# A change to a kernel

A Trainium2 kernel in raw Bass. Each change is traced through the code before it is run; then its result is given, and at the end why.

## The inputs

From the reference program:

~~~python
kernel_name = 'mk_adj_preln_d4_adj_r2_88bc3b'
~~~

The reference program's inputs, by name, type and shape:

~~~text
x: float32 [1354, 512]
adj: float32 [1354, 1354]
L1_gnn_adj_scaling_factor: float32 []
L1_gnn_weight: float32 [512, 512]
L1_gnn_wgt_alpha: float32 []
L1_gnn_act_alpha: float32 []
L1_gnn_act_alpha2: float32 []
L2_gnn_W1: float32 [512, 64]
L2_gnn_W2: float32 [64, 64]
L2_gnn_W3: float32 [512, 64]
L2_gnn_U1_0: float32 [512, 512]
L2_gnn_U1_1: float32 [512, 512]
L2_gnn_U2_0: float32 [512, 512]
L2_gnn_U2_1: float32 [512, 512]
L2_gnn_gamma: float32 [512]
L2_gnn_beta: float32 [512]
L3_gnn_W: float32 [8, 512, 64]
L3_gnn_a1: float32 [8, 64]
L3_gnn_a2: float32 [8, 64]
L3_gnn_W1: float32 [256, 512]
L3_gnn_b1: float32 [256]
L3_gnn_W2: float32 [128, 256]
L3_gnn_b2: float32 [128]
L3_gnn_W3: float32 [256, 128]
L3_gnn_b3: float32 [256]
L3_gnn_W4: float32 [512, 256]
L3_gnn_b4: float32 [512]
~~~

## The kernel

This version passes the check below. Parts that the changes do not touch are left out, as marked.

~~~python
import concourse.bass as bass
from concourse import mybir
F32 = mybir.dt.float32
BF16 = mybir.dt.bfloat16
ALU = mybir.AluOpType
ACT = mybir.ActivationFunctionType
AX_X = mybir.AxisListType.X
N, D, P = 1354, 512, 128
NT = -(-N // P)
NP = NT * P
DC = D // P
HEADS, HD, ATTN = 8, 64, 64
CHUNKS = [(0, 512), (512, 1024), (1024, N)]
MAGIC = 1.5 * 2.0 ** 23
ACT_LEVELS = 15.0
WGT_LEVELS = 7.0
LEAD_ROWS = ((range(0, 2), range(9, NT)),) * 2
OWN_ROWS = range(2, 9)
FIRST_PICK = 16
# ... lines 20 to 26 stand in the diff
    sem_names = """
        const_id0 const_ready x_in scal_in w_in attn_w_in wsum_ready wtot_done wsq_ready wtot2_done
        w12_done w12_kept sqrt_in sqrt_out link row0_in row1_in deg_done rsum_done l0_product
        l0_scaled l0_half at0_in at1_in p1_product p1_added a_high a_rest a_mid a_low p2_product
        p2_added p3_product p3_added p4_product p4_added q_a q_b xi_ready xi_turned xi_copied
        sup_done sup_a sup_b sup_c q_ready q_staged logits nmax exp_done pt_turned pt_copied
        att_done ln_stats ln_affine ln_tile pads_ready h3_ready h3_turned h3_copied g0_done g1_done qk_done
        g0_kept g1_kept xa_ready xa_turned xa_copied xu_done xu_kept g2_done qk2_done qk2_kept
        search_e search_s own_mid ctl lead_mid verdict lead_moved tally act_sum rk_ready g2_kept
        z_added qk_kept u_in x_spilled pick0 pick1 pick2 pick3 keep_ready gam_in beta_in x_beta
        x3_ready x_back h4_ready h4_turned h4_copied wh_done wh_kept wa_done wa_kept scores_done scores_kept mask_sign
        ed_turned ed_row wcat_in mask_done rows_out db0_in db1_in dmax_step dmax_kept ab_ready
        ab_turned ab_rows ab_out ab0_in ab1_in wh_staged low_ready t_ready t_own p_exp t_masked
        t_masked_own p_used h0_ready h1_ready head_kept sums_out sums_in inverses inv_in ev_b ev_c ev_exp enc_ready mlp_in
        o1_done o1_kept o2_done o2_kept o3_done o3_kept y4_done out_a out_ready out_stored
    """.split()
    S = {n: nc.alloc_semaphore(n) for n in sem_names}
    stage = {i: nc.alloc_semaphore(f"stage{i}_ended") for i in (10,)}
    WORDS = 53208
    arena = nc.alloc_sbuf_tensor("arena", [P, WORDS], F32)
# ... lines 47 to 53 left out
    def nodes(off):
        return view(off, NT * D).rearrange("p (t d) -> p t d", d=D)
    oF = [region(NT * D) for _ in range(4)]
    F = [nodes(o) for o in oF]
# ... lines 58 to 62 left out
    U = view(oU, 2 * DC * D).rearrange("p (u c d) -> p u c d", u=2, c=DC)
# ... lines 64 to 69 left out
    oXA = region(2 * D)
    XA = [view(oXA + b * D, D) for b in range(2)]
    oHT = region(2 * D)
    HT = [view(oHT + b * D, D) for b in range(2)]
# ... lines 74 to 76 left out
    scratch1 = view(oHT + D, N // 2).bitcast(BF16)
# ... lines 78 to 85 left out
    (deg, dinv, rsum, rinv, lna, lnb, rad, root, nmax, Zs, tau, lo, hi, Fm, mid, ge, kept, rk) = cols
# ... lines 87 to 93 left out
    bound, signs, base = deg, rsum, rad
    def bank(i, w=512):
        return ps[:, i * 512:i * 512 + w]
    wq = view(oF[3], 1024).bitcast(BF16).rearrange("p (c d) -> p c d", d=D)
# ... lines 98 to 103 left out
    w1t = view(oF[1], D)[0:ATTN, :]
    w2 = view(oF[1] + D, ATTN)[0:ATTN, :]
    stats = view(oQS, 6 * NT).rearrange("p (t s) -> p t s", s=6)
    lt = [view(oQS + 80 + i * NT, NT) for i in range(4)]
    A_PARTS = [[view(oE + (3 * i + b) * NP // 2, NP // 2).bitcast(BF16) for b in range(3)] for i in range(3)]
    a_left = view(oE + 9 * NP // 2, NP)
    q16 = view(oE + 11 * NP // 2, NT * D // 2).bitcast(BF16).rearrange("p (t d) -> p t d", d=D)
    mean_var = view(oQS + 80, 2 * NT).rearrange("p (t j) -> p t j", j=2)
# ... lines 112 to 118 left out
    gamma_b = view(oU + 2048, D)
    beta_b = view(oHT, D)
    Wa = view(oU + 2560, DC * 16).rearrange("p (c j) -> p c j", j=16)
    mask_raw = [QKT, view(oU + 2624, NP)]
    WT = view(oF[2], DC * D).rearrange("p (q d) -> p q d", d=D)
    a_heads = view(oF[2] + DC * D, 4 * DC).rearrange("p (q s u) -> p q s u", s=2, u=2)
    Wcat = view(oU, 2048).rearrange("p (c d) -> p c d", d=D)
# ... lines 126 to 161 left out
    def tiles(body, after_two=None):
        def run(e):
            body(0, 0, 0)
            body(1, 1, 0)
            if after_two:
                after_two()
            with e.Fori(1, NT // 2) as p:
                body(2 * p, 0, p)
                body(2 * p + 1, 1, p)
            body(NT - 1, 0, NT // 2)
# ... lines 172 to 186 left out
    def col(c, t):
        return c[:, bass.ds(t, 1)]
# ... lines 189 to 205 left out
    MOVES = TRIALS - PAIR
    block = nc.Block()
    with block:
        @block.sync
        def _(e):
            def at_block(t, b):
                e.dma_start(ST[b], ins["adjT_blocks"][bass.ds(t, 1), :, :].rearrange("o p n -> (o p) n")).then_inc(S[f"at{b}_in"], 16)
            def split_block(t):
                if t >= 2:
                    e.wait_ge(S["a_rest"], t - 1)
                e.dma_start(PT[t % 2], ins["adjT_blocks"][t:t + 1, :, :].rearrange("o p n -> (o p) n")).then_inc(S[f"row{t % 2}_in"], 16)
            def load_at_blocks(used, first=0):
                for t in range(first, NT):
                    two_back(e, S[used], t)
                    at_block(t, t % 2)
# ... lines 221 to 235 stand in the diff
            e.wait_ge(S["rsum_done"], NT)
            for t in range(NT):
                two_back(e, S["p1_product"], t)
                at_block(t, t % 2)
                if t == 1:
                    split_block(0)
                    split_block(1)
                if t in BLOCKS_AT:
                    split_block(2 + BLOCKS_AT.index(t))
            e.wait_ge(S["q_a"], 1)
            e.dma_start(U[:, 0], ins["L2_gnn_U1_0"].rearrange("(c p) d -> p c d", p=P)).then_inc(S["u_in"], 16)
            e.dma_start(U[:, 1], ins["L2_gnn_U1_1"].rearrange("(c p) d -> p c d", p=P)).then_inc(S["u_in"], 16)
            e.wait_ge(S["p1_product"], NT)
            at_block(0, 0)
# ... lines 250 to 257 left out
            e.dma_start(U[:, 0], ins["L2_gnn_U2_0"].rearrange("(c p) d -> p c d", p=P)).then_inc(S["u_in"], 16)
            e.dma_start(U[:, 1], ins["L2_gnn_U2_1"].rearrange("(c p) d -> p c d", p=P)).then_inc(S["u_in"], 16)
# ... lines 260 to 263 left out
            e.dma_start(gamma_b, ins["gamma_b"]).then_inc(S["gam_in"], 16)
            e.dma_start(F[1], spill.rearrange("(t p) d -> p t d", p=P)).then_inc(S["x_back"], 16)
            e.wait_ge(S["p4_product"], NT)
            e.dma_start(WT, ins["WT"].rearrange("p (q d) -> p q d", d=D)).then_inc(S["wcat_in"], 16)
            e.dma_start(a_heads, ins["a_heads"].rearrange("p (q s u) -> p q s u", s=2, u=2)).then_inc(S["wcat_in"], 16)
            e.dma_start(Wcat, ins["Wcat"].rearrange("(c p) m -> p c m", p=P)).then_inc(S["wcat_in"], 16)
            for t in range(NT):
                two_back(e, S["mask_sign"], t)
                e.dma_start(mask_raw[t % 2], ins["adj_rows"][t * P:(t + 1) * P, :]).then_inc(S[f"row{t % 2}_in"], 16)
            e.wait_ge(S["pt_turned"], 2 * NT)
            def load_mask_t(t):
                if t >= 2:
                    e.wait_ge(S["mask_sign"], NT + t - 1)
                e.dma_start(PT[t % 2], ins["adjT_rows"][t * P:(t + 1) * P, :]).then_inc(S[f"row{t % 2}_in"], 16)
# ... lines 278 to 282 left out
            for b in range(2):
                e.dma_start(DB[b], rows_dram[b:b + 1, 0:N].to_broadcast([P, N])).then_inc(S[f"db{b}_in"], 16)
            for h in range(2, HEADS):
# ... lines 286 to 288 left out
                e.dma_start(DB[h % 2], rows_dram[h:h + 1, 0:N].to_broadcast([P, N])).then_inc(S[f"db{h % 2}_in"], 16)
# ... lines 290 to 292 left out
            def load_ab(h, b):
                for i in range(2):
                    e.dma_start(AB[b][i], rows_dram[bass.ds(h + 8 + 8 * i, 1), 0:N].to_broadcast([P, N])).then_inc(S[f"ab{b}_in"], 16)
# ... lines 296 to 319 left out
            e.dma_start(m1, ins["M1"].rearrange("(c p) m -> p c m", p=P)).then_inc(S["mlp_in"], 16)
            e.dma_start(m2, ins["M2"].rearrange("(c p) m -> p c m", p=P)).then_inc(S["mlp_in"], 16)
            e.dma_start(m3, ins["M3"]).then_inc(S["mlp_in"], 16)
            e.dma_start(m4, ins["M4"].rearrange("(c p) m -> p c m", p=P)).then_inc(S["mlp_in"], 16)
            e.dma_start(b4b, ins["b4_b"]).then_inc(S["mlp_in"], 16)
            e.dma_start(bcols[:, 0:5], ins["bcols"]).then_inc(S["mlp_in"], 16)
# ... lines 326 to 333 left out
        def _(e):
            e.memset(ident, 0.0).then_inc(S["const_id0"], 1)
            e.memset(identb, 0.0).then_inc(S["const_id0"], 1)
            e.memset(ones, 1.0).then_inc(S["const_id0"], 1)
            e.memset(far, FAR).then_inc(S["const_id0"], 1)
            e.wait_ge(S["const_id0"], 3)
            e.affine_select(out=ident, in_=ident, compare_op=ALU.not_equal, fill=1.0, base=0,
                            pattern=[[-1, P]], channel_multiplier=1).then_inc(S["const_ready"], 1)
            e.affine_select(out=identb, in_=identb, compare_op=ALU.not_equal, fill=1.0, base=0,
                            pattern=[[-1, P]], channel_multiplier=1).then_inc(S["const_ready"], 1)
            e.wait_ge(S["beta_in"], 16)
            for t in range(NT):
                e.wait_ge(S["h3_ready"], t + 1)
                e.tensor_tensor(out=F[0][:, t, :], in0=F[0][:, t, :], in1=beta_b, op=ALU.add).then_inc(S["x_beta"], 1)
            e.wait_ge(S["ln_tile"], 2 * NT)
# ... lines 349 to 356 left out
            for s in range(2):
                e.wait_ge(S["exp_done"], NT * (s + 1))
                for g, rows in enumerate(LEAD_ROWS[s]):
# ... lines 360 to 363 left out
                    for j in range(TRIALS):
# ... lines 365 to 367 left out
                        step(e.tensor_scalar(ge[:, c], signs[:, c], float(N), mid[:, c], ALU.add, ALU.mult))
                        e.tensor_scalar(Fm[:, c], ge[:, c], 0.5, tau[:, c], ALU.mult, ALU.add).then_inc(S["tally"], 1)
            end_stage(e, 10)
            e.memset(encT[:, :, N:NP], 0.0)
            e.memset(QKT[:, N:NP], 1.0).then_inc(S["pads_ready"], 1)
            for h in range(HEADS):
                for i, k in enumerate(BY_POOL):
                    e.wait_ge(S["t_ready"], h * len(BY_POOL) + (i + 1))
                    e.tensor_tensor(out=TP[k % 4], in0=TP[k % 4], in1=maskT[:, k, 0:N], op=ALU.add).then_inc(S["t_masked"], 1)
        @block.scalar
        def _(e):
            roots = [0]
            def root_of(width_, first=0):
                roots[0] += 1
                e.wait_ge(S["sqrt_in"], roots[0])
# ... lines 383 to 403 stand in the diff
                two_back(e, S["sup_done"], t)
                e.activation(XIT[t % 2], bank(2 + t % 2, 256).bitcast(BF16), ACT.Copy).then_inc(S["xi_copied"], 1)
            def split_high(t):
                e.wait_ge(S[f"row{t % 2}_in"], ROWS_IN[t % 2] + 16 * (t // 2 + 1))
                if t >= 3:
                    e.wait_ge(S["p2_product"], t - 2)
                e.activation(A_PARTS[0][t % 3], PT[t % 2], ACT.Copy).then_inc(S["a_high"], 1)
            def split_mid(t):
                e.wait_ge(S["a_rest"], t + 1)
                e.activation(A_PARTS[1][t % 3], a_left, ACT.Copy).then_inc(S["a_mid"], 1)
            def relu_of(t, done):
                e.activation(F[1][:, t, :], F[0][:, t, :], ACT.Relu, scale=col(lna, t), bias=col(lnb, t)).then_inc(S[done], 1)
            for t in range(NT):
                if t:
                    copy_xi(t - 1)
                root_of(1, t)
                if t in SPLIT_AT:
                    split_high(SPLIT_AT.index(t))
                e.wait_ge(S["ln_tile"], t + 1)
# ... lines 423 to 432 left out
            for t in range(NT):
                if t + 3 < NT:
                    split_high(t + 3)
                root_of(1, t)
                if t + 3 < NT:
                    split_mid(t + 3)
                e.wait_ge(S["ln_tile"], NT + t + 1)
# ... lines 440 to 451 left out
            def softmax(s):
                def body(t, b, p):
                    if not isinstance(t, int) or t < NT - 1:
                        stage_q(s, t + 1, 1 - b)
                    e.wait_ge(S["nmax"], NT * s + t + 1)
                    e.activation(E[:, t, :], ps[:, b * 1536:b * 1536 + N], ACT.Exp, bias=col(nmax, t), accum_out=col(Zs, t)).then_inc(S["exp_done"], 1)
                return body
            def above(s, g, j):
# ... lines 460 to 467 left out
                e.activation(ACT_SCRATCH[0], E[:, t, :], ACT.Sign, bias=mid[:, t:t + 1],
                             accum_out=signs[:, t:t + 1]).then_inc(S["act_sum"], 1)
            def excess(s, g, j):
# ... lines 471 to 474 left out
                e.activation(ACT_SCRATCH[1], E[:, t, :], ACT.Relu, bias=mid[:, t:t + 1],
                             accum_out=bound[:, t:t + 1]).then_inc(S["act_sum"], 1)
            def judge(s, g, j):
# ... lines 478 to 481 left out
                e.activation(ge[:, t:t + 1], bound[:, t:t + 1], ACT.Sign, scale=-1.0, bias=Fm[:, t:t + 1]).then_inc(S["verdict"], 1)
            def move(s, g, j):
                t = LEAD_ROWS[s][g][j % PAIR]
                e.wait_ge(S["verdict"], TRIALS * (2 * s + g) + j + 1)
                e.activation(mid[:, t:t + 1], ge[:, t:t + 1], ACT.Identity, scale=width(j // PAIR + 1),
                             bias=mid[:, t:t + 1]).then_inc(S["lead_moved"], 1)
# ... lines 488 to 505 left out
            def scaled(t):
# ... lines 507 to 510 left out
                e.activation(XA[t % 2], bank(6 + t % 2), ACT.Identity, scale=rk[:, t:t + 1]).then_inc(S["xa_ready"], 1)
# ... lines 512 to 573 left out
            def mask_signs(t):
                e.wait_ge(S[f"row{t % 2}_in"], ROWS_AGAIN[t % 2] + 16 * (t // 2 + 1))
                e.wait_ge(S["keep_ready"], NT + (704 * (t + 1) - 1) // N + 1)
                e.activation(mneg[:, t, :], mask_raw[t % 2], ACT.Sign).then_inc(S["mask_sign"], 1)
            def mask_far(t):
                e.wait_ge(S["mask_sign"], t + 1)
                e.activation(mneg[:, t, :], mneg[:, t, :], ACT.Identity, scale=-FAR, bias=far).then_inc(S["mask_done"], 1)
            def mask_t_signs(t):
                e.wait_ge(S[f"row{t % 2}_in"], ROWS_LAST[t % 2] + 16 * (t // 2 + 1))
                e.wait_ge(S["keep_ready"], 2 * NT)
                e.activation(maskT[:, t, :], PT[t % 2], ACT.Sign).then_inc(S["mask_sign"], 1)
            def mask_t_far(t):
                e.wait_ge(S["mask_sign"], NT + t + 1)
                e.activation(maskT[:, t, :], maskT[:, t, :], ACT.Identity, scale=-FAR, bias=far).then_inc(S["mask_done"], 1)
            def masks(first, last):
                mask_signs(first)
                for t in range(first + 1, last):
                    mask_signs(t)
# ... lines 592 to 598 stand in the diff
                e.wait_ge(S["h4_turned"], t + 1)
                e.activation(F[1][:, t, :], bank(t % 2), ACT.Copy).then_inc(S["h4_copied"], 1)
            def keep_scores(first, last):
                e.wait_ge(S["scores_done"], last)
                e.activation(both[:, first:last, :].rearrange("p t j -> p (t j)"), score_cols(first, last), ACT.Copy).then_inc(S["scores_kept"], 1)
            def keep_wh(t):
                e.wait_ge(S["wh_done"], t + 1)
                e.activation(Wh[:, t, :], bank(t % 2), ACT.Copy).then_inc(S["wh_kept"], 1)
            masks(0, 4)
            turned(1, 6)
            root_of(4, 0)
            masks(4, 7)
            turned(1, 7)
            masks(7, 10)
            turned(1, 8)
            root_of(4, 0)
            root_of(3, 4)
# ... lines 616 to 622 left out
            root_of(3, 4)
            root_of(2, 7)
            h4(1, 4, 7)
            root_of(2, 7)
            root_of(1, 9)
# ... lines 628 to 631 left out
            root_of(1, 9)
            keep_h4(7)
            root_of(1, 10)
            h4(3, 9, 10)
            keep_h4(8)
            root_of(1, 10)
# ... lines 638 to 655 left out
            def head(h):
# ... lines 657 to 660 left out
                for k in range(NT):
# ... lines 662 to 666 left out
                    e.activation(PP[k % 4], TP[k % 4], ACT.Exp, bias=ed2[:, k, h:h + 1]).then_inc(S["p_exp"], 1)
# ... lines 668 to 688 left out
            for m in range(2):
                e.wait_ge(S["o1_done"], m + 1)
                e.activation(o1T[:, m, :], ps[:, m * 1536:m * 1536 + NP], ACT.Relu, bias=bcols[:, m:m + 1]).then_inc(S["o1_kept"], 1)
            e.wait_ge(S["o2_done"], 1)
            e.activation(o2T, ps[:, 0:NP], ACT.Relu, bias=bcols[:, 2:3]).then_inc(S["o2_kept"], 1)
            for m in range(2):
                e.wait_ge(S["o3_done"], m + 1)
                off = (1 - m) * 1536
                e.activation(o3T[:, m, :], ps[:, off:off + NP], ACT.Relu, bias=bcols[:, 3 + m:4 + m]).then_inc(S["o3_kept"], 1)
        @block.vector
        def _(e):
            chain = [0]
            roots = [0]
            def link(ins_):
                chain[0] += 1
                ins_.then_inc(S["link"], 1)
                e.wait_ge(S["link"], chain[0])
            def ts(out_, in_, s1, s2, op0, op1=None):
                if op1 is None:
                    return e.tensor_scalar(out_, in_, s1, None, op0)
                return e.tensor_scalar(out_, in_, s1, s2, op0, op1)
            def inverse_root(w, dst, first=0):
                r, q = root[:, first:first + w], rad[:, first:first + w]
                roots[0] += 1
                e.wait_ge(S["sqrt_out"], roots[0])
                link(e.reciprocal(dst, r))
                link(e.tensor_tensor(out=dst, in0=dst, in1=q, op=ALU.mult))
                link(e.tensor_tensor(out=dst, in0=dst, in1=r, op=ALU.add))
                link(ts(dst, dst, 0.5, None, ALU.mult))
                link(e.reciprocal(dst, dst))
            def layer_norm_stats(src):
# ... lines 720 to 736 stand in the diff
                link(ts(w_cen, w_raw, small[:, 1:2], None, ALU.subtract))
                e.scalar_tensor_tensor(out=w_raw, in0=w_cen, scalar=1.0, in1=w_cen, op0=ALU.mult, op1=ALU.mult,
                                       accum_out=small[:, 2:3]).then_inc(S["wsq_ready"], 1)
            def weight_levels():
                e.wait_ge(S["wtot2_done"], 1)
                ts(rad[:, 0:1], bank(4, 1), 1.0 / (D * D - 1), None, ALU.mult).then_inc(S["sqrt_in"], 1)
                inverse_root(1, small[:, 3:4])
                e.wait_ge(S["scal_in"], 16)
                link(e.reciprocal(small[:, 4:8], scal[:, 0:4]))
                link(ts(w_cen, w_cen, small[:, 3:4], small[:, 5:6], ALU.mult, ALU.mult))
                link(ts(w_cen, w_cen, -1.0, 1.0, ALU.max, ALU.min))
                link(ts(w_cen, w_cen, WGT_LEVELS, MAGIC, ALU.mult, ALU.add))
                link(ts(wq.rearrange("p c d -> p (c d)"), w_cen, MAGIC, None, ALU.subtract))
                link(e.tensor_tensor(out=small[:, 8:9], in0=scal[:, 1:2], in1=scal[:, 2:3], op=ALU.mult))
                link(ts(small[:, 8:9], small[:, 8:9], 1.0 / (ACT_LEVELS * WGT_LEVELS), None, ALU.mult))
# ... lines 752 to 761 stand in the diff
                e.scalar_tensor_tensor(out=Smat[:, t, :], in0=ST[b], scalar=0.0, in1=PT[b], op0=ALU.add, op1=ALU.add,
                                       accum_out=col(deg, t)).then_inc(S["deg_done"], 1)
            def start_root(t):
                e.wait_ge(S["deg_done"], t + 1)
                link(ts(col(deg, t), col(deg, t), 0.5, 1.0, ALU.mult, ALU.add))
                e.tensor_scalar(col(rad, t), col(deg, t), 1e-30, None, ALU.max).then_inc(S["sqrt_in"], 1)
            def scale_h(t):
                inverse_root(1, col(dinv, t), t)
                link(e.scalar_tensor_tensor(out=col(dinv, t), in0=col(deg, t), scalar=0.0, in1=col(dinv, t), op0=ALU.is_gt, op1=ALU.mult))
# ... lines 771 to 779 stand in the diff
            link(ts(rinv, rsum, 1.0, 1e-12, ALU.add, ALU.max))
            link(e.reciprocal(rinv, rinv))
            e.wait_ge(S["w_in"], 16)
            e.tensor_reduce(out=small[:, 0:1], in_=w_raw, op=ALU.add, axis=AX_X).then_inc(S["wsum_ready"], 1)
            for t in range(NT):
                b = t % 2
                e.wait_ge(S["l0_product"], t + 1)
                if t >= 2:
                    e.wait_ge(S["l0_scaled"], t - 1)
                e.scalar_tensor_tensor(out=XA[b], in0=bank(t % 8), scalar=0.5, in1=F[1][:, t, :], op0=ALU.mult, op1=ALU.add).then_inc(S["l0_half"], 1)
                e.wait_ge(S["l0_half"], NT + t + 1)
                ts(F[2][:, t, :], XA[b], col(dinv, t), None, ALU.mult).then_inc(S["l0_scaled"], 1)
                if t == EARLY - 1:
# ... lines 793 to 809 stand in the diff
                    e.wait_ge(S["a_low"], t)
                e.tensor_tensor(out=a_left, in0=PT[t % 2], in1=A_PARTS[0][t % 3], op=ALU.subtract).then_inc(S["a_rest"], 1)
            def split_low(t):
                e.wait_ge(S["a_mid"], t + 1)
                if t >= 3:
                    e.wait_ge(S["p2_product"], t - 2)
                e.tensor_tensor(out=A_PARTS[2][t % 3], in0=a_left, in1=A_PARTS[1][t % 3], op=ALU.subtract).then_inc(S["a_low"], 1)
            def quantise_input(t):
                b = t % 2
                e.wait_ge(S["h1_ready"], t + 1)
                two_back(e, S["q_ready"], t)
                ts(QT[b], F[1][:, t, :], small[:, 6:7], 1.0, ALU.mult, ALU.min).then_inc(S["q_a"], 1)
                e.wait_ge(S["q_a"], t + 1)
                ts(SQ[b], QT[b], ACT_LEVELS, MAGIC, ALU.mult, ALU.add).then_inc(S["q_b"], 1)
                e.wait_ge(S["q_b"], t + 1)
                two_back(e, S["xi_turned"], t)
                ts(XI[b], SQ[b], MAGIC, None, ALU.subtract).then_inc(S["xi_ready"], 1)
            def quantise_support(t):
                b = t % 2
                e.wait_ge(S["sup_done"], t + 1)
                ts(QT[b], bank(4 + b), small[:, 8:9], 0.0, ALU.mult, ALU.max).then_inc(S["sup_a"], 1)
                e.wait_ge(S["sup_a"], t + 1)
                ts(SQ[b], QT[b], small[:, 7:8], 1.0, ALU.mult, ALU.min).then_inc(S["sup_b"], 1)
                e.wait_ge(S["sup_b"], t + 1)
                ts(QT[b], SQ[b], ACT_LEVELS, MAGIC, ALU.mult, ALU.add).then_inc(S["sup_c"], 1)
                e.wait_ge(S["sup_c"], t + 1)
                ts(q16[:, t, :], QT[b], MAGIC, None, ALU.subtract).then_inc(S["q_ready"], 1)
            for t in range(NT):
                e.wait_ge(S["p1_product"], t + 1)
                e.tensor_tensor(out=F[0][:, t, :], in0=bank(t % 2), in1=F[0][:, t, :], op=ALU.add).then_inc(S["p1_added"], 1)
                e.wait_ge(S["p1_added"], t + 1)
# ... lines 841 to 847 stand in the diff
                if t in SPLIT_AT:
                    split_low(SPLIT_AT.index(t))
            quantise_support(NT - 2)
            quantise_support(NT - 1)
            for t in range(NT):
                e.wait_ge(S["p2_product"], t + 1)
                e.scalar_tensor_tensor(out=F[0][:, t, :], in0=bank(6 + t % 2), scalar=small[:, 9:10], in1=F[0][:, t, :],
                                       op0=ALU.mult, op1=ALU.add).then_inc(S["p2_added"], 1)
                e.wait_ge(S["p2_added"], t + 1)
# ... lines 857 to 863 stand in the diff
                def body(t, b, p):
                    e.wait_ge(S["logits"], NT * s + t + 1)
                    e.tensor_reduce(out=col(nmax, t), in_=ps[:, b * 1536:b * 1536 + N], op=ALU.max, axis=AX_X, negate=True).then_inc(S["nmax"], 1)
                return body
            passes, mids = [0], [0]
            def halve(rows, r):
                own, cs, before = len(rows), slice(rows[0], rows[-1] + 1), passes[0]
                for j, t in enumerate(rows):
                    if passes[0] >= 2:
                        e.wait_ge(S["search_e"], passes[0] - 1)
                    e.scalar_tensor_tensor(out=OWN_SCRATCH[passes[0] % 2], in0=E[:, t, :], scalar=mid[:, t:t + 1], in1=E[:, t, :],
                                           op0=ALU.is_gt, op1=ALU.mult, accum_out=Fm[:, t:t + 1]).then_inc(S["search_e"], 1)
                    passes[0] += 1
                    if j == 0:
                        ts(base[:, cs], mid[:, cs], width(r + 1), None, ALU.subtract).then_inc(S["search_s"], 1)
# ... lines 879 to 882 left out
                e.scalar_tensor_tensor(out=mid[:, cs], in0=ge[:, cs], scalar=width(r), in1=base[:, cs],
                                       op0=ALU.mult, op1=ALU.add).then_inc(S["own_mid"], 1)
                e.wait_ge(S["own_mid"], mids[0])
            def begin_own(rows):
                cs = slice(rows[0], rows[-1] + 1)
                link(ts(tau[:, cs], Zs[:, cs], P_TOP, None, ALU.mult))
                link(e.memset(mid[:, cs], 0.5))
            def end_own(rows):
                cs = slice(rows[0], rows[-1] + 1)
                link(e.tensor_copy(lo[:, cs], mid[:, cs]))
                link(ts(hi[:, cs], mid[:, cs], 2.0 ** -ROUNDS, None, ALU.add))
            def end_lead(s, g):
                cs = slice(LEAD_ROWS[s][g][0], LEAD_ROWS[s][g][-1] + 1)
                e.wait_ge(S["verdict"], TRIALS * (2 * s + g + 1))
                link(ts(lo[:, cs], ge[:, cs], 0.0, 2.0 ** -ROUNDS, ALU.is_lt, ALU.mult))
                link(e.tensor_tensor(out=hi[:, cs], in0=lo[:, cs], in1=mid[:, cs], op=ALU.subtract))
                link(ts(lo[:, cs], hi[:, cs], 2.0 ** -ROUNDS, None, ALU.subtract))
            def add_p3(t):
                e.wait_ge(S["p3_product"], t + 1)
                e.wait_ge(S["g0_kept"], t + 1)
                e.scalar_tensor_tensor(out=F[2][:, t, :], in0=bank(6 + t % 2), scalar=rinv[:, t:t + 1], in1=F[2][:, t, :],
                                       op0=ALU.mult, op1=ALU.add).then_inc(S["p3_added"], 1)
            def add_p4(t):
                e.wait_ge(S["p4_product"], t + 1)
                e.wait_ge(S["xu_kept"], t + 1)
                e.scalar_tensor_tensor(out=F[0][:, t, :], in0=bank(6 + t % 2), scalar=rinv[:, t:t + 1], in1=F[0][:, t, :],
                                       op0=ALU.mult, op1=ALU.add).then_inc(S["p4_added"], 1)
            def add_attention(t):
                e.wait_ge(S["att_done"], NT + t + 1)
                e.wait_ge(S["rk_ready"], NT + t + 1)
                e.scalar_tensor_tensor(out=F[0][:, t, :], in0=bank(6 + t % 2), scalar=rk[:, t:t + 1], in1=F[0][:, t, :],
                                       op0=ALU.mult, op1=ALU.add).then_inc(S["z_added"], 1)
                e.wait_ge(S["z_added"], t + 1)
                layer_norm_stats(F[0])(t, t % 2, 0)
            def mark(ins_):
                chain[0] += 1
                ins_.then_inc(S["link"], 1)
            def variances(first, last):
                for t in range(first, last):
                    mark(e.bn_aggr(out=mean_var[:, t, :], in_=stats[:, t, :]))
                e.wait_ge(S["link"], chain[0])
                ts(rad[:, first:last], mean_var[:, first:last, 1], 0.25, 0.25 * EPS, ALU.mult, ALU.add).then_inc(S["sqrt_in"], 1)
            def inverse_deviations(first, last):
                r, q, dst = root[:, first:last], rad[:, first:last], lna[:, first:last]
                roots[0] += 1
                e.wait_ge(S["sqrt_out"], roots[0])
                link(e.reciprocal(dst, r))
                link(e.tensor_tensor(out=dst, in0=dst, in1=q, op=ALU.mult))
# ... lines 931 to 937 stand in the diff
                e.wait_ge(S["gam_in"], 16)
                for t in range(first, last):
                    mark(e.scalar_tensor_tensor(out=F[0][:, t, :], in0=F[0][:, t, :], scalar=mean_var[:, t, 0:1], in1=gamma_b,
                                                op0=ALU.subtract, op1=ALU.mult))
                e.wait_ge(S["link"], chain[0])
                e.wait_ge(S["x_back"], 16)
                for t in range(first, last):
                    e.scalar_tensor_tensor(out=F[0][:, t, :], in0=F[0][:, t, :], scalar=col(lna, t), in1=F[1][:, t, :],
                                           op0=ALU.mult, op1=ALU.add).then_inc(S["x3_ready"], 1)
            def x3_begin(first, last):
                e.wait_ge(S["x3_ready"], last)
                for t in range(first, last):
                    mark(e.bn_stats(out=stats[:, t, :], in_=F[0][:, t, :]))
                e.wait_ge(S["link"], chain[0])
                variances(first, last)
            def x3_end(first, last):
                inverse_deviations(first, last)
                e.scalar_tensor_tensor(out=lnb[:, first:last], in0=mean_var[:, first:last, 0], scalar=-1.0, in1=lna[:, first:last],
                                       op0=ALU.mult, op1=ALU.mult).then_inc(S["ln_affine"], 1)
            def select(s, t, b, in_bracket):
# ... lines 958 to 961 left out
                e.scalar_tensor_tensor(out=Pt, in0=Et, scalar=col(hi, t), in1=Et, op0=ALU.is_gt, op1=ALU.mult,
                                       accum_out=col(Fm, t)).then_inc(S["pick0"], 1)
                e.wait_ge(S["pick0"], n + 1)
                e.tensor_tensor(out=Rem[b], in0=col(tau, t), in1=col(Fm, t), op=ALU.subtract).then_inc(S["pick1"], 1)
                e.scalar_tensor_tensor(out=Et, in0=Et, scalar=col(lo, t), in1=Et, op0=in_bracket, op1=ALU.mult).then_inc(S["pick1"], 1)
                e.wait_ge(S["pick1"], 2 * n + 2)
                e.tensor_tensor_scan(sc[:, 1:N + 1], Et, Pt, 0.0, ALU.add, ALU.subtract).then_inc(S["pick2"], 1)
# ... lines 969 to 971 left out
                e.scalar_tensor_tensor(out=Pt, in0=Pt, scalar=1.0, in1=Et, op0=ALU.mult, op1=ALU.max,
                                       accum_out=col(kept, t)).then_inc(S["keep_ready"], 1)
                e.wait_ge(S["keep_ready"], n + 1)
                e.reciprocal(col(rk, t), col(kept, t)).then_inc(S["rk_ready"], 1)
# ... lines 976 to 1033 left out
            def dmax(b, h):
                for t in range(NT):
# ... lines 1036 to 1039 left out
                    e.tensor_tensor_reduce(out=junk[t % len(junk)], in0=DB[b], in1=mneg[:, t, 0:N], scale=1.0, scalar=4 * FAR,
                                           op0=ALU.add, op1=ALU.max, accum_out=Dst[b][:, t:t + 1]).then_inc(S["dmax_step"], 1)
# ... lines 1042 to 1044 left out
            for h in range(HEADS):
                e.wait_ge(S[f"db{h % 2}_in"], 16 * (h // 2 + 1))
# ... lines 1047 to 1052 left out
            link(e.tensor_tensor(out=c1, in0=Dm, in1=es, op=ALU.add))
            link(e.scalar_tensor_tensor(out=c2, in0=c1, scalar=ALPHA, in1=c1, op0=ALU.mult, op1=ALU.max))
            link(e.tensor_tensor(out=abc[:, :, 0:8], in0=es, in1=c2, op=ALU.subtract))
            link(e.scalar_tensor_tensor(out=abc[:, :, 8:16], in0=es, scalar=ALPHA, in1=c2, op0=ALU.mult, op1=ALU.subtract))
            link(ts(ed8, ed, 1.0 - ALPHA, None, ALU.mult))
            ts(ed2, ed, ALPHA, None, ALU.mult).then_inc(S["ab_ready"], 1)
# ... lines 1059 to 1062 left out
            def invert(pair):
                e.wait_ge(S["sums_in"], 16 * (pair + 1))
                e.reciprocal(by_node, by_node).then_inc(S["inverses"], 1)
# ... lines 1066 to 1069 left out
            def divide_last(pair):
                e.wait_ge(S["head_kept"], 12 * (pair + 1))
                e.reciprocal(sums, sums).then_inc(S["inverses"], 1)
# ... lines 1073 to 1075 left out
            def clip(pair):
# ... lines 1077 to 1079 left out
                ts(neg, heads2, 0.0, None, ALU.min).then_inc(S["ev_c"], 1)
            def elu(pair):
                e.wait_ge(S["ev_exp"], pair + 1)
                dst = encT[:, pair, 0:N]
                e.scalar_tensor_tensor(out=dst, in0=neg, scalar=-1.0, in1=heads2, op0=ALU.add, op1=ALU.max).then_inc(S["enc_ready"], 1)
            def head(h):
                b = h % 2
                e.wait_ge(S[f"ab{b}_in"], 32 * (h // 2 + 1))
# ... lines 1088 to 1091 left out
                for k in range(NT):
                    ring_free(e, S["p_exp"], h, k)
                    e.scalar_tensor_tensor(out=TP[k % 4], in0=AB[b][0], scalar=ed8[:, k, h:h + 1], in1=low,
                                           op0=ALU.add, op1=ALU.max).then_inc(S["t_own" if k in BY_VECTOR else "t_ready"], 1)
                    if k - 1 in BY_VECTOR:
# ... lines 1097 to 1099 left out
                        e.tensor_tensor(out=T, in0=T, in1=maskT[:, k - 1, 0:N], op=ALU.add).then_inc(S["t_masked_own"], 1)
# ... lines 1101 to 1108 left out
            def finish(t, b, p):
                e.wait_ge(S["y4_done"], t + 1)
                two_back(e, S["out_ready"], t)
                e.tensor_tensor(out=XA[b], in0=bank(6 + b), in1=b4b, op=ALU.add).then_inc(S["out_a"], 1)
                e.wait_ge(S["out_a"], t + 1)
                e.tensor_tensor(out=F[0][:, t, :], in0=XA[b], in1=F[0][:, t, :], op=ALU.add).then_inc(S["out_ready"], 1)
            tiles(finish)(e)
        @block.tensor
        def _(e):
            def product(acc, lhs, rhs, last_open=False):
                for k in range(NT):
                    last = e.matmul(acc, lhs[:, k, :], rhs[:, k, :], start=(k == 0), stop=(k == NT - 1 and not last_open))
                return last
            def adjacency_product(name, rhs, base_bank, loads_before, free, with_self):
                def body(t, b, p):
                    e.wait_ge(S[f"at{b}_in"], 16 * (loads_before[b] + p + 1))
                    two_back(e, S[free], t)
                    last = product(bank(base_bank + b), STk[b], rhs, with_self)
                    if with_self:
                        last = e.matmul(bank(base_bank + b), ident, rhs[:, t, :], start=False, stop=True)
                    last.then_inc(S[f"{name}_product"], 1)
                return body
            e.wait_ge(S["const_id0"], 3)
            e.wait_ge(S["const_ready"], 2)
            e.wait_ge(S["attn_w_in"], 48)
# ... lines 1134 to 1146 stand in the diff
                    e.wait_ge(S["l0_half"], NT + 4)
                    e.matmul(bank(3, 1), ones, small[:, 0:1], start=True, stop=True).then_inc(S["wtot_done"], 1)
                if t == EARLY + 1:
                    e.wait_ge(S["wsq_ready"], 1)
                    e.wait_ge(S["l0_half"], NT + 5)
                    e.matmul(bank(4, 1), ones, small[:, 2:3], start=True, stop=True).then_inc(S["wtot2_done"], 1)
            for t in range(EARLY, NT):
                if t >= 8:
                    e.wait_ge(S["l0_half"], NT + t - 7)
                for k in range(NT):
                    last = e.matmul(bank(t % 8), Smat[:, k, t * P:(t + 1) * P], F[1][:, k, :], start=(k == 0), stop=(k == NT - 1))
                last.then_inc(S["l0_product"], 1)
                sum_weights(t)
            e.wait_ge(S["l0_scaled"], NT)
            def turn_xi(t):
# ... lines 1162 to 1231 left out
            def logits(s):
                def body(t, b, p):
                    e.wait_ge(S["q_staged"], NT * s + t + 1)
                    two_back(e, S["exp_done"], t, NT * s)
                    for a, z in CHUNKS:
                        last = e.matmul(ps[:, b * 1536 + a:b * 1536 + z], QS[b], QKT[:, a:z], start=True, stop=True)
                    last.then_inc(S["logits"], 1)
                return body
# ... lines 1240 to 1408 left out
def kernel(**inputs):
# ... lines 1410 to 1423 left out
    arrays = {
# ... lines 1425 to 1434 left out
        "gamma_b": broad(g["L2_gnn_gamma"]), "beta_b": broad(g["L2_gnn_beta"]),
        "Wcat": np.ascontiguousarray(g["L3_gnn_W"].transpose(1, 0, 2)).reshape(D, HEADS * HD),
        "WT": np.ascontiguousarray(g["L3_gnn_W"].reshape(4, 2, D, HD).transpose(1, 3, 0, 2)).reshape(P, 4 * D),
# ... lines 1438 to 1445 left out
    ins = {n: nc.dram_tensor(n, a.shape, mb.dt.from_np(a.dtype), kind="ExternalInput").ap() for n, a in arrays.items()}
    out = nc.dram_tensor("out", [N, D], F32, kind="ExternalOutput").ap()
    spill = nc.dram_tensor("x_spill", [NP, D], F32, kind="Internal").ap()
    rows = nc.dram_tensor("score_rows", [24, NP], F32, kind="Internal").ap()
    build(nc, ins, out, spill, rows)
    r = run(nc, [arrays], core_ids=[0])
    return r.results[0]["out"]
~~~

## The check

Each version is built for the chip and then run in the instruction-level simulator with its race detector on. The run must end, and the outputs must be finite and agree with the reference within bounds. A version can fail by a data race, a semaphore race, a deadlock, NaN or inf, wrong values, a read of memory that it has not written, or a refusal by the build. The simulator fills memory that was never written with NaN and refuses most reads of bytes that still belong to an earlier tile.

## Change 1, to the kernel above

~~~diff
--- before.py
+++ after.py
@@ -20,7 +20,7 @@
 ROUNDS = 24
 P_TOP = 0.9
 EPS = 1e-5
-EARLY = 7
+EARLY = 8
 FAR = -1.0e30
 ALPHA = 0.2
 def build(nc, ins, out, spill, rows_dram):
@@ -221,15 +221,15 @@
             e.dma_start(w1t, ins["W1T"]).then_inc(S["attn_w_in"], 16)
             e.dma_start(w2, ins["L2_gnn_W2"]).then_inc(S["attn_w_in"], 16)
             e.dma_start(WQK[:, :, ATTN:], ins["L2_gnn_W3"].rearrange("(c p) m -> p c m", p=P)).then_inc(S["attn_w_in"], 16)
-            e.dma_start(beta_b, ins["beta_b"]).then_inc(S["beta_in"], 16)
-            e.dma_start(F[0], ins["x"].rearrange("(t p) d -> p t d", p=P)).then_inc(S["x_in"], 16)
             for t in range(NT):
                 b = t % 2
+                e.dma_start(F[0][:, t, :], ins["x"][t * P:(t + 1) * P, :]).then_inc(S["x_in"], 16)
                 if t >= 2:
                     e.wait_ge(S["deg_done"], t - 1)
                     e.wait_ge(S["rsum_done"], t - 1)
                 e.dma_start(ST[b], ins["adj_rows"][t * P:(t + 1) * P, :]).then_inc(S[f"row{b}_in"], 16)
                 e.dma_start(PT[b], ins["adjT_rows"][t * P:(t + 1) * P, :]).then_inc(S[f"row{b}_in"], 16)
+            e.dma_start(beta_b, ins["beta_b"]).then_inc(S["beta_in"], 16)
             e.dma_start(scal[:, 0:5], ins["scalars"]).then_inc(S["scal_in"], 16)
             e.dma_start(w_raw.rearrange("p (c d) -> p c d", d=D), ins["L1_gnn_weight"].rearrange("(c p) d -> p c d", p=P)).then_inc(S["w_in"], 16)
             e.wait_ge(S["deg_done"], NT)
@@ -383,21 +383,16 @@
                 e.activation(root[:, first:first + width_], rad[:, first:first + width_], ACT.Sqrt).then_inc(S["sqrt_out"], 1)
             e.wait_ge(S["w12_done"], 1)
             e.activation(WQK[:, :, 0:ATTN], ps[:, 7 * 512:7 * 512 + DC * ATTN].rearrange("p (c m) -> p c m", m=ATTN), ACT.Copy).then_inc(S["w12_kept"], 1)
-            def norm_relu(ready, i):
-                e.wait_ge(S["ln_affine"], i + 1)
-                def body(t, b, p):
-                    e.activation(F[1][:, t, :], F[0][:, t, :], ACT.Relu, scale=col(lna, t), bias=col(lnb, t)).then_inc(S[ready], 1)
-                return body
-            root_of(NT)
-            h0 = norm_relu("h0_ready", 0)
             for t in range(NT):
                 b = t % 2
-                h0(t, b, 0)
+                root_of(1, t)
+                e.wait_ge(S["ln_affine"], t + 1)
+                e.activation(F[1][:, t, :], F[0][:, t, :], ACT.Relu, scale=col(lna, t), bias=col(lnb, t)).then_inc(S["h0_ready"], 1)
+                root_of(1, t)
                 e.wait_ge(S[f"row{b}_in"], 32 * (t // 2 + 1))
                 if t >= 1:
                     e.wait_ge(S["rsum_done"], t)
                 e.activation(F[2][:, 0:3, :].rearrange("p t d -> p (t d)")[:, 0:NP], ST[b], ACT.Copy, accum_out=col(rsum, t)).then_inc(S["rsum_done"], 1)
-                root_of(1, t)
             root_of(1)
             def copy_xi(t):
                 e.wait_ge(S["xi_turned"], t + 1)
@@ -592,7 +587,7 @@
                     mask_far(t - 1)
                 mask_far(last - 1)
             def h4(group, first, last):
-                e.wait_ge(S["ln_affine"], group + 2)
+                e.wait_ge(S["ln_affine"], NT + group + 1)
                 for t in range(first, last):
                     e.activation(F[1][:, t, :], F[0][:, t, :], ACT.Relu, scale=col(lna, t), bias=col(lnb, t)).then_inc(S["h4_ready"], 1)
             def keep_h4(t):
@@ -720,17 +715,6 @@
                 def body(t, b, p):
                     e.bn_stats(out=stats[:, t, :], in_=src[:, t, :]).then_inc(S["ln_stats"], 1)
                 return body
-            def layer_norm_columns(i):
-                e.wait_ge(S["ln_stats"], NT * (i + 1))
-                me, se, mo, so = (stats[:, :, j] for j in (1, 2, 4, 5))
-                link(e.tensor_tensor(out=lt[0], in0=me, in1=mo, op=ALU.add))
-                link(e.tensor_tensor(out=lt[1], in0=me, in1=mo, op=ALU.subtract))
-                link(e.tensor_tensor(out=lt[1], in0=lt[1], in1=lt[1], op=ALU.mult))
-                link(e.tensor_tensor(out=lt[2], in0=se, in1=so, op=ALU.add))
-                link(ts(lt[2], lt[2], 1.0 / D, EPS, ALU.mult, ALU.add))
-                e.scalar_tensor_tensor(out=rad, in0=lt[1], scalar=0.25, in1=lt[2], op0=ALU.mult, op1=ALU.add).then_inc(S["sqrt_in"], 1)
-                inverse_root(NT, lna)
-                e.scalar_tensor_tensor(out=lnb, in0=lt[0], scalar=-0.5, in1=lna, op0=ALU.mult, op1=ALU.mult).then_inc(S["ln_affine"], 1)
             def weight_spread():
                 e.wait_ge(S["wtot_done"], 1)
                 link(ts(small[:, 1:2], bank(3, 1), 1.0 / (D * D), None, ALU.mult))
@@ -752,10 +736,17 @@
                 link(e.tensor_tensor(out=small[:, 9:10], in0=scal[:, 0:1], in1=small[:, 4:5], op=ALU.mult))
                 link(e.tensor_tensor(out=small[:, 9:10], in0=small[:, 9:10], in1=scal[:, 3:4], op=ALU.mult))
                 link(ts(small[:, 9:10], small[:, 9:10], 1.0 / ACT_LEVELS, None, ALU.mult))
-            e.wait_ge(S["x_in"], 16)
-            for t in range(NT):
-                layer_norm_stats(F[0])(t, t % 2, 0)
-            layer_norm_columns(0)
+            def norm_begin(t):
+                link(e.bn_stats(out=stats[:, t, :], in_=F[0][:, t, :]))
+                link(e.bn_aggr(out=mean_var[:, t, :], in_=stats[:, t, :]))
+                ts(col(rad, t), mean_var[:, t, 1:2], 0.25, 0.25 * EPS, ALU.mult, ALU.add).then_inc(S["sqrt_in"], 1)
+            def norm_end(t, done):
+                roots[0] += 1
+                e.wait_ge(S["sqrt_out"], roots[0])
+                link(e.reciprocal(col(lna, t), col(root, t)))
+                link(e.scalar_tensor_tensor(out=col(lna, t), in0=col(lna, t), scalar=col(rad, t), in1=col(root, t), op0=ALU.mult, op1=ALU.add))
+                link(e.reciprocal(col(lna, t), col(lna, t)))
+                e.tensor_scalar(col(lnb, t), mean_var[:, t, 0:1], col(lna, t), -1.0, ALU.mult, ALU.mult).then_inc(S[done], 1)
             def sum_rows(t):
                 b = t % 2
                 e.wait_ge(S[f"row{b}_in"], 32 * (t // 2 + 1))
@@ -771,9 +762,12 @@
                 e.wait_ge(S["h0_ready"], t + 1)
                 ts(F[1][:, t, :], F[1][:, t, :], col(dinv, t), None, ALU.mult).then_inc(S["l0_half"], 1)
             for t in range(NT):
-                sum_rows(t)
+                e.wait_ge(S["x_in"], 16 * (t + 1))
+                norm_begin(t)
                 if t:
                     scale_h(t - 1)
+                sum_rows(t)
+                norm_end(t, "ln_affine")
                 start_root(t)
             scale_h(NT - 1)
             e.wait_ge(S["rsum_done"], NT)
@@ -793,17 +787,6 @@
                     weight_spread()
                 if t == EARLY + 1:
                     weight_levels()
-            def norm_begin(t):
-                link(e.bn_stats(out=stats[:, t, :], in_=F[0][:, t, :]))
-                link(e.bn_aggr(out=mean_var[:, t, :], in_=stats[:, t, :]))
-                ts(col(rad, t), mean_var[:, t, 1:2], 0.25, 0.25 * EPS, ALU.mult, ALU.add).then_inc(S["sqrt_in"], 1)
-            def norm_end(t):
-                roots[0] += 1
-                e.wait_ge(S["sqrt_out"], roots[0])
-                link(e.reciprocal(col(lna, t), col(root, t)))
-                link(e.scalar_tensor_tensor(out=col(lna, t), in0=col(lna, t), scalar=col(rad, t), in1=col(root, t), op0=ALU.mult, op1=ALU.add))
-                link(e.reciprocal(col(lna, t), col(lna, t)))
-                e.tensor_scalar(col(lnb, t), mean_var[:, t, 0:1], col(lna, t), -1.0, ALU.mult, ALU.mult).then_inc(S["ln_tile"], 1)
             def split_left(t):
                 e.wait_ge(S["a_high"], t + 1)
                 if t:
@@ -841,7 +824,7 @@
                 norm_begin(t)
                 if t >= 2:
                     quantise_support(t - 2)
-                norm_end(t)
+                norm_end(t, "ln_tile")
                 if t in SPLIT_AT:
                     split_left(SPLIT_AT.index(t))
                 quantise_input(t)
@@ -857,7 +840,7 @@
                 norm_begin(t)
                 if t + 3 < NT:
                     split_left(t + 3)
-                norm_end(t)
+                norm_end(t, "ln_tile")
                 if t + 3 < NT:
                     split_low(t + 3)
             def row_max(s):
@@ -931,7 +914,7 @@
                 link(e.tensor_tensor(out=dst, in0=dst, in1=r, op=ALU.add))
                 link(e.reciprocal(dst, dst))
             def y_begin(first, last):
-                e.wait_ge(S["ln_stats"], NT + last)
+                e.wait_ge(S["ln_stats"], last)
                 variances(first, last)
             def y_end(first, last):
                 inverse_deviations(first, last)
@@ -1134,13 +1117,13 @@
             for c in range(DC):
                 last = e.matmul(bank(7)[:, c * ATTN:(c + 1) * ATTN], w1t[:, c * P:(c + 1) * P], w2, start=True, stop=True)
             last.then_inc(S["w12_done"], 1)
+            e.wait_ge(S["w12_kept"], 1)
             for k in range(NT):
                 e.wait_ge(S["l0_half"], k + 1)
                 for t in range(EARLY):
                     last = e.matmul(bank(t), Smat[:, k, t * P:(t + 1) * P], F[1][:, k, :], start=(k == 0), stop=(k == NT - 1))
                     if k == NT - 1:
                         last.then_inc(S["l0_product"], 1)
-            e.wait_ge(S["w12_kept"], 1)
             def sum_weights(t):
                 if t == EARLY:
                     e.wait_ge(S["wsum_ready"], 1)
~~~

### Trace

1. The hunks in order:
- `EARLY` goes from 7 to 8, so first-pass products use banks 0..7.
- Sync: one `x` load becomes NT = 11 loads of `F[0][:, t, :]`, each adding 16 to `x_in`. The `beta_b` load moves after the row loads.
- Scalar: one wide root and norm become, per t, `root_of(1, t)`, a wait `ln_affine >= t + 1`, the Relu, `root_of(1, t)` and then the row sum.
- `h4` waits on `NT + group + 1`.
- Vector: `layer_norm_columns` is removed. `norm_begin` and `norm_end(t, done)` move up.
- Vector's first loop now waits on `x_in` at `16 * (t + 1)`, then runs norm_begin, scale_h(t-1), sum_rows, norm_end and start_root.
- The two later `norm_end` calls name `"ln_tile"`, and `y_begin` waits `ln_stats >= last`.
- Tensor: the `w12_kept` wait moves ahead of the first products.

2. `EARLY = 8`. Bank 7 held the w12 product, read by the scalar copy that increments `w12_kept`. The tensor engine now writes bank 7 at k = 0, t = 7. `e.wait_ge(S["w12_kept"], 1)` stands before that loop, and the scalar copy precedes the scalar loop, so it does not depend on these products. Bank 7 is ordered.

3. The tail of layer 0 runs t = 8, 9, 10 in banks 0, 1, 2, waiting on `l0_half` at NT+1, NT+2, NT+3. `sum_weights(8)` waits NT+4 and writes bank 3. `sum_weights(9)` waits NT+5 and writes bank 4. Vector runs `weight_spread` at t = 7, when `l0_half` reaches NT+8. The tensor engine can therefore reach `wtot_done` after product 8. `weight_spread` gives `wsq_ready`, and `weight_levels` at t = 9 needs `wtot2_done`, which follows product 9. No product returns to bank 3 or 4 in this pass. No cycle and no overwritten bank here.

4. Square root counts. Vector t = 0: `norm_begin` makes `sqrt_in` 1, `norm_end` waits `sqrt_out` 1, `start_root` makes `sqrt_in` 2. Vector t = 1: `norm_begin` makes 3, `scale_h(0)` waits `sqrt_out` 2, `norm_end(1)` waits 3, `start_root` makes 4. Scalar t = 0 waits 1, then `ln_affine` 1, then 2. Scalar t = 1 waits 3, then 4. At t = 10 the scalar waits are 21 and 22, and `scale_h(10)` waits 22. The weight root is the 23rd on both sides. The counts agree.

5. Could the column `rad[t]` or `root[t]` be overwritten early? `start_root(t)` rewrites `rad[t]` after `norm_end`'s linked fused operation has read it. The second square root overwrites `root[t]` only after that `sqrt_in`. The `link` waits close it.

6. Deadlock through the row loads: row load t waits `deg_done >= t - 1` and `rsum_done >= t - 1`. For t = 2 both need only tile 0. Scalar reaches its row sum 0 after root 2, which needs `sum_rows(0)` from row load 0. Row load 1 has no gate. A middle trip, t = 5, needs rows 0..3 finished, and vector at t = 5 has no wait of its own on `rsum_done` in the printed lines. Nothing waits in a circle.

7. `x_in`. Sync's order is: x0, ST0, PT0, x1, ST1, PT1, x2, and only then `e.wait_ge(S["deg_done"], t - 1)` for t = 2. The x load stands ahead of that wait. Three loads, x0, x1 and x2, can all be in flight with the same semaphore `x_in`. Vector at t = 0 waits `x_in >= 16`, then `bn_stats` reads `F[0][:, 0, :]`.

8. Does anything make that 16 belong to x0? A [128, 512] load is split over 16 DMA engines, each posting +1 when its own share lands. The Trainium skill's DMA page says that two DMAs in flight on one semaphore can meet a wait before the first has fully landed, because the second's early completions fill the count. It also says that completion is not FIFO per issuing engine. Ten increments of x0 plus six of x1 make 16 while six shares of x0 are missing. Queue order on sync does not close this.

9. Does a gate close it later? At t = 1 the wait is 32, while x2 is ungated before vector's tile 0 work. Load x3 is issued after load 2's gates, `deg_done >= 1` and `rsum_done >= 1`, so vector's first wait has passed by then, but x1 or x2 may still be in flight when it waits for 32. The same ambiguity holds through the middle: x(t+1) and x(t+2) may be outstanding around the wait for x(t). At t = 10 the wait is 176, the full total, and is exact. The former code had one load and one wait of 16, also exact. The printed row loads use two semaphores by slot and waits of 32 per pair, with gates before reuse. `x_in` lacks both.

10. Other renumbered waits. `layer_norm_columns(0)` raised `ln_affine` once; now `norm_end` raises it NT times, so `group + 2` becomes `NT + group + 1`, which matches. `ln_stats` loses the first NT increments, so `NT + last` becomes `last`, which matches `layer_norm_stats` inside `add_attention`. Any further waiter on `ln_stats` or `x_in` in left-out lines cannot be seen.

11. Operands. `mean_var` at oQS+80 takes 22 words, clear of the 66 words of `stats`. It is written by `bn_aggr` before use. `norm_end` passes `[P, 1]` fp32 scalars, as its former layer 1 use did. `beta_b` in `oHT` is read by gpsimd behind `beta_in >= 16`, so its later load remains covered.

12. Weighing. Banks, root counts, ordering of columns and renumbered waits hold in the printed lines. The fault is `x_in`: the very first vector wait can be met by increments of different loads. It exists on the structure alone, whichever timing occurs. It also implies a possible read of `F[0][:, 0, :]` before it lands, but the ambiguous wait is met first. The forecast is a semaphore race at vector's wait on `x_in`.

Verdict before the run: it fails with a semaphore race (chance of passing: 6 in 100).

### Result

The version failed with a semaphore race.

~~~text
SemaphoreRace: DVE (I-4521) waits for semaphore $102 x_in >= 16, which can be met by SP (I-55) (incremented it to 16) and also by SP (I-61) (incremented it to 48): on hardware the wait may pass after either.
~~~

## Trying a fix

Steps 7 to 9 found it: I-55 and I-61 fit x0 and x2, whose 16s bring `x_in` to 16 and 48 around DVE's wait for 16. Each x load must follow vector's preceding `x_in` wait; `norm_begin`'s `sqrt_in` increment already marks that point, without another semaphore.

~~~diff
--- before.py
+++ after.py
@@ -224,4 +224,6 @@
             for t in range(NT):
                 b = t % 2
+                if t:
+                    e.wait_ge(S["sqrt_in"], 2 * t - 1)
                 e.dma_start(F[0][:, t, :], ins["x"][t * P:(t + 1) * P, :]).then_inc(S["x_in"], 16)
                 if t >= 2:
~~~

`norm_begin(t - 1)` raises `sqrt_in` to 2t - 1 after vector waited for x(t - 1), so one x load is outstanding and every `x_in` total is exact. That increment needs neither x(t) nor row load t, so sync gains no cycle. The per-tile stream stays and no semaphore is added. What remains is an unseen waiter or a fault that the first one hid, perhaps over reused space in left-out lines. Chance of passing: 83 in 100.

The patched version passed the check.

The run confirms the repair; the patched version was not run on a chip. With at most one x load outstanding, each `x_in` total belongs to its own load. It gives up overlap between x loads, and holds row load t behind `norm_begin(t - 1)`. "Each x load must follow vector's preceding `x_in` wait" is too strong: a wait by sync for `x_in >= 16 * t` before load t would also serve, because an increment ordered after the ones that a wait counted is safe. Three semaphores taken by `t % 3`, with the printed `deg_done` gates, would serve too; two would not where the x load stands, because x2 is issued before any gate.

## Why change 1 failed

The deciding rule is on the Trainium skill's DMA page: a load's 16 comes from engines that finish independently, so a count that several loads in flight share does not name one of them. Before the change, a single x load had the semaphore to itself, and its wait was for the whole total. On a chip, `bn_stats` could read part of `F[0][:, 0, :]` before it lands, by that page; not run.

The trace in hindsight. The forecast was right; steps 7 and 8 decided it. The result settles the doubt of step 8 for the first wait. The later waits of step 9 are not named by the message, and the patch makes them exact along with the first. The patched version keeps the bank, root-count and renumbering edits of steps 2 to 6 and 10, and its pass agrees with what those steps concluded, though no hunk was run alone. Step 10 left unseen waiters open, and said so.

To carry over. When one DMA load is split into several that increment one semaphore, count how many can be in flight before each wait; a wait is not tied to its own load when a later load's increments are ordered neither after that wait nor after the increments that it counts, whatever the queue order.
